# Self-attention pass: longer unrolled loop body, with the step count, bank rotation and group indexing that derive from it

A Trainium2 kernel in raw Bass, reviewed for correctness before it was run.

## The reference

~~~python
import numpy as np
import jax
import jax.numpy as jnp
def _softmax(x, axis=-1):
    return jax.nn.softmax(x, axis=axis)
def _gelu(x):
    return jax.nn.gelu(x, approximate=True)
def _silu(x):
    return jax.nn.silu(x)
def _sigmoid(x):
    return jax.nn.sigmoid(x)
def _layernorm(x, axis=-1, eps=1e-05):
    m = jnp.mean(x, axis=axis, keepdims=True)
    v = jnp.var(x, axis=axis, keepdims=True)
    return (x - m) / jnp.sqrt(v + eps)
def _scatter_add(tgt, idx, src, axis=0):
    return tgt.at[idx].add(src)
def _segment_sum(src, seg, n):
    return jax.ops.segment_sum(src, seg, n)
kernel_name = 'mk_pixart_seq_d2_seqx_r2_ecfdef'
def setup_inputs(seed: int=0):
    np.random.seed(seed)
    _w = jnp.asarray
    def _rec_inputs():
        import jax
        import jax.numpy as jnp
        _rk = jax.random.key(seed)
        x = -0.0003929 + 0.9999 * jax.random.normal(jax.random.fold_in(_rk, 1), (2, 2048, 512), jnp.float32)
        _lenS = 2048 - jax.random.randint(jax.random.fold_in(_rk, 7), (2,), 0, max(1, 2048 // 4) + 1, jnp.int32)
        _lenS2 = 77 - jax.random.randint(jax.random.fold_in(_rk, 8), (2,), 0, max(1, 77 // 4) + 1, jnp.int32)
        _ctx_1024P = jax.random.normal(jax.random.fold_in(_rk, 11), (2, 16, 512), jnp.float32)
        _ctx_1024c = jax.random.dirichlet(jax.random.fold_in(_rk, 511), 0.3 * jnp.ones((16,), jnp.float32), (2, 77))
        _ctx_1024t = jnp.einsum('bsk,bkd->bsd', _ctx_1024c, _ctx_1024P)
        _ctx_1024t = _ctx_1024t * jax.lax.rsqrt(jnp.mean(jnp.square(_ctx_1024t)) + 1e-12) * 0.953939
        ctx_1024 = -1.39393e-06 + 0.999914 * (_ctx_1024t + 0.3 * jax.random.normal(jax.random.fold_in(_rk, 611), (2, 77, 512), jnp.float32))
        cond_1024 = -0.00920427 + 1.00102 * jax.random.normal(jax.random.fold_in(_rk, 12), (2, 512), jnp.float32)
        return (x, ctx_1024, cond_1024)
    x, ctx_1024, cond_1024 = _rec_inputs()
    def _L0_xcond_setup():
        import jax, jax.numpy as jnp
        import numpy as np
        EPS = 1e-05
        def _ada_ln(x, c, W_ss, b_ss):
            mu = jnp.mean(x, axis=-1, keepdims=True)
            var = jnp.mean((x - mu) ** 2, axis=-1, keepdims=True)
            h = (x - mu) / jnp.sqrt(var + EPS)
            ss = jax.nn.silu(c) @ W_ss + b_ss
            scale, bias = jnp.split(ss, 2, axis=-1)
            return (1.0 + scale)[:, None, :] * h + bias[:, None, :]
        key = jax.random.key(seed)
        ks = jax.random.split(key, 12)
        B, Lq, Lkv, H = (8, 1024, 256, 512)
        s = 0.02
        return {'x_q': jax.random.normal(ks[0], (B, Lq, H), jnp.float32), 'x_kv': jax.random.normal(ks[1], (B, Lkv, H), jnp.float32), 't_vec': jax.random.normal(ks[2], (B, H), jnp.float32), 'Wq': jax.random.normal(ks[3], (H, H), jnp.float32) * s, 'bq': jnp.zeros((H,), jnp.float32), 'Wkv': jax.random.normal(ks[4], (H, 2 * H), jnp.float32) * s, 'bkv': jnp.zeros((2 * H,), jnp.float32), 'Wp': jax.random.normal(ks[5], (H, H), jnp.float32) * s, 'bp': jnp.zeros((H,), jnp.float32), 'Wss_q': jax.random.normal(ks[6], (H, 2 * H), jnp.float32) * s, 'bss_q': jnp.zeros((2 * H,), jnp.float32), 'Wss_kv': jax.random.normal(ks[7], (H, 2 * H), jnp.float32) * s, 'bss_kv': jnp.zeros((2 * H,), jnp.float32)}
    _L0_xcond_all = _L0_xcond_setup()
    _L0_xcond_in = {k: v for k, v in _L0_xcond_all.items() if k in ('Wq', 'bq', 'Wkv', 'bkv', 'Wp', 'bp', 'Wss_q', 'bss_q', 'Wss_kv', 'bss_kv')}
    del _L0_xcond_all
    def _L1_xcond_setup():
        import jax, jax.numpy as jnp
        import numpy as np
        EPS = 1e-06
        H = 16
        def layer_norm(x, gamma=None, beta=None):
            x32 = x.astype(jnp.float32)
            mu = jnp.mean(x32, axis=-1, keepdims=True)
            var = jnp.var(x32, axis=-1, keepdims=True)
            y = (x32 - mu) * jax.lax.rsqrt(var + EPS)
            if gamma is not None:
                y = y * gamma + beta
            return y.astype(x.dtype)
        def mha(q, k, v):
            B, Nq, C = q.shape
            d = C // H
            qh = q.reshape(B, Nq, H, d)
            kh = k.reshape(B, k.shape[1], H, d)
            vh = v.reshape(B, v.shape[1], H, d)
            scores = jnp.einsum('bqhd,bkhd->bhqk', qh, kh) / jnp.sqrt(jnp.asarray(d, q.dtype))
            attn = jax.nn.softmax(scores, axis=-1)
            out = jnp.einsum('bhqk,bkhd->bqhd', attn, vh)
            return out.reshape(B, Nq, C)
        key = jax.random.key(seed)
        ks = jax.random.split(key, 24)
        B, N, C, M, Cc = (4, 1024, 512, 512, 512)
        hid = 4 * C
        s = 0.02
        return {'x': jax.random.normal(ks[0], (B, N, C), jnp.float32), 'mod': jax.random.normal(ks[1], (B, C), jnp.float32), 'context': jax.random.normal(ks[2], (B, M, Cc), jnp.float32), 'ada_w': jax.random.normal(ks[3], (C, 6 * C), jnp.float32) * s, 'ada_b': jnp.zeros((6 * C,), jnp.float32), 'qkv_w': jax.random.normal(ks[4], (C, 3 * C), jnp.float32) * s, 'qkv_b': jnp.zeros((3 * C,), jnp.float32), 'self_o_w': jax.random.normal(ks[5], (C, C), jnp.float32) * s, 'self_o_b': jnp.zeros((C,), jnp.float32), 'norm2_g': jnp.ones((C,), jnp.float32), 'norm2_b': jnp.zeros((C,), jnp.float32), 'q_w': jax.random.normal(ks[6], (C, C), jnp.float32) * s, 'q_b': jnp.zeros((C,), jnp.float32), 'kv_w': jax.random.normal(ks[7], (Cc, 2 * C), jnp.float32) * s, 'kv_b': jnp.zeros((2 * C,), jnp.float32), 'cross_o_w': jax.random.normal(ks[8], (C, C), jnp.float32) * s, 'cross_o_b': jnp.zeros((C,), jnp.float32), 'mlp_w1': jax.random.normal(ks[9], (C, hid), jnp.float32) * s, 'mlp_b1': jnp.zeros((hid,), jnp.float32), 'mlp_w2': jax.random.normal(ks[10], (hid, C), jnp.float32) * s, 'mlp_b2': jnp.zeros((C,), jnp.float32)}
    _L1_xcond_all = _L1_xcond_setup()
    _L1_xcond_in = {k: v for k, v in _L1_xcond_all.items() if k in ('ada_w', 'ada_b', 'qkv_w', 'qkv_b', 'self_o_w', 'self_o_b', 'norm2_g', 'norm2_b', 'q_w', 'q_b', 'kv_w', 'kv_b', 'cross_o_w', 'cross_o_b', 'mlp_w1', 'mlp_b1', 'mlp_w2', 'mlp_b2')}
    del _L1_xcond_all
    return {'x': x, 'ctx_1024': ctx_1024, 'cond_1024': cond_1024, 'L0_xcond_Wq': _L0_xcond_in['Wq'], 'L0_xcond_bq': _L0_xcond_in['bq'], 'L0_xcond_Wkv': _L0_xcond_in['Wkv'], 'L0_xcond_bkv': _L0_xcond_in['bkv'], 'L0_xcond_Wp': _L0_xcond_in['Wp'], 'L0_xcond_bp': _L0_xcond_in['bp'], 'L0_xcond_Wss_q': _L0_xcond_in['Wss_q'], 'L0_xcond_bss_q': _L0_xcond_in['bss_q'], 'L0_xcond_Wss_kv': _L0_xcond_in['Wss_kv'], 'L0_xcond_bss_kv': _L0_xcond_in['bss_kv'], 'L1_xcond_ada_w': _L1_xcond_in['ada_w'], 'L1_xcond_ada_b': _L1_xcond_in['ada_b'], 'L1_xcond_qkv_w': _L1_xcond_in['qkv_w'], 'L1_xcond_qkv_b': _L1_xcond_in['qkv_b'], 'L1_xcond_self_o_w': _L1_xcond_in['self_o_w'], 'L1_xcond_self_o_b': _L1_xcond_in['self_o_b'], 'L1_xcond_norm2_g': _L1_xcond_in['norm2_g'], 'L1_xcond_norm2_b': _L1_xcond_in['norm2_b'], 'L1_xcond_q_w': _L1_xcond_in['q_w'], 'L1_xcond_q_b': _L1_xcond_in['q_b'], 'L1_xcond_kv_w': _L1_xcond_in['kv_w'], 'L1_xcond_kv_b': _L1_xcond_in['kv_b'], 'L1_xcond_cross_o_w': _L1_xcond_in['cross_o_w'], 'L1_xcond_cross_o_b': _L1_xcond_in['cross_o_b'], 'L1_xcond_mlp_w1': _L1_xcond_in['mlp_w1'], 'L1_xcond_mlp_b1': _L1_xcond_in['mlp_b1'], 'L1_xcond_mlp_w2': _L1_xcond_in['mlp_w2'], 'L1_xcond_mlp_b2': _L1_xcond_in['mlp_b2']}
def reference(x, ctx_1024, cond_1024, L0_xcond_Wq, L0_xcond_bq, L0_xcond_Wkv, L0_xcond_bkv, L0_xcond_Wp, L0_xcond_bp, L0_xcond_Wss_q, L0_xcond_bss_q, L0_xcond_Wss_kv, L0_xcond_bss_kv, L1_xcond_ada_w, L1_xcond_ada_b, L1_xcond_qkv_w, L1_xcond_qkv_b, L1_xcond_self_o_w, L1_xcond_self_o_b, L1_xcond_norm2_g, L1_xcond_norm2_b, L1_xcond_q_w, L1_xcond_q_b, L1_xcond_kv_w, L1_xcond_kv_b, L1_xcond_cross_o_w, L1_xcond_cross_o_b, L1_xcond_mlp_w1, L1_xcond_mlp_b1, L1_xcond_mlp_w2, L1_xcond_mlp_b2):
    import jax
    import jax.numpy as jnp
    def _L0_xcond_ref(x_q, x_kv, t_vec, Wq, bq, Wkv, bkv, Wp, bp, Wss_q, bss_q, Wss_kv, bss_kv):
        import jax, jax.numpy as jnp
        import numpy as np
        EPS = 1e-05
        def _ada_ln(x, c, W_ss, b_ss):
            mu = jnp.mean(x, axis=-1, keepdims=True)
            var = jnp.mean((x - mu) ** 2, axis=-1, keepdims=True)
            h = (x - mu) / jnp.sqrt(var + EPS)
            ss = jax.nn.silu(c) @ W_ss + b_ss
            scale, bias = jnp.split(ss, 2, axis=-1)
            return (1.0 + scale)[:, None, :] * h + bias[:, None, :]
        B, Lq, H = x_q.shape
        Lkv = x_kv.shape[1]
        nh = 16
        dh = H // nh
        xq = _ada_ln(x_q, t_vec, Wss_q, bss_q)
        xkv = _ada_ln(x_kv, t_vec, Wss_kv, bss_kv)
        q = (xq @ Wq + bq).reshape(B, Lq, nh, dh)
        kv = (xkv @ Wkv + bkv).reshape(B, Lkv, 2, nh, dh)
        k = kv[:, :, 0]
        v = kv[:, :, 1]
        scores = jnp.einsum('bqhd,bkhd->bhqk', q, k) / jnp.sqrt(jnp.float32(dh))
        attn = jax.nn.softmax(scores, axis=-1)
        out = jnp.einsum('bhqk,bkhd->bqhd', attn, v).reshape(B, Lq, H)
        return x_q + (out @ Wp + bp)
    def _L1_xcond_ref(x, mod, context, ada_w, ada_b, qkv_w, qkv_b, self_o_w, self_o_b, norm2_g, norm2_b, q_w, q_b, kv_w, kv_b, cross_o_w, cross_o_b, mlp_w1, mlp_b1, mlp_w2, mlp_b2):
        import jax, jax.numpy as jnp
        import numpy as np
        EPS = 1e-06
        H = 16
        def layer_norm(x, gamma=None, beta=None):
            x32 = x.astype(jnp.float32)
            mu = jnp.mean(x32, axis=-1, keepdims=True)
            var = jnp.var(x32, axis=-1, keepdims=True)
            y = (x32 - mu) * jax.lax.rsqrt(var + EPS)
            if gamma is not None:
                y = y * gamma + beta
            return y.astype(x.dtype)
        def mha(q, k, v):
            B, Nq, C = q.shape
            d = C // H
            qh = q.reshape(B, Nq, H, d)
            kh = k.reshape(B, k.shape[1], H, d)
            vh = v.reshape(B, v.shape[1], H, d)
            scores = jnp.einsum('bqhd,bkhd->bhqk', qh, kh) / jnp.sqrt(jnp.asarray(d, q.dtype))
            attn = jax.nn.softmax(scores, axis=-1)
            out = jnp.einsum('bhqk,bkhd->bqhd', attn, vh)
            return out.reshape(B, Nq, C)
        C = x.shape[-1]
        m = jax.nn.silu(mod) @ ada_w + ada_b
        shift_msa, scale_msa, gate_msa, shift_mlp, scale_mlp, gate_mlp = [c[:, None, :] for c in jnp.split(m, 6, axis=-1)]
        h = layer_norm(x)
        h = h * (1.0 + scale_msa) + shift_msa
        qkv = h @ qkv_w + qkv_b
        q, k, v = jnp.split(qkv, 3, axis=-1)
        h = mha(q, k, v) @ self_o_w + self_o_b
        x = x + h * gate_msa
        h = layer_norm(x, norm2_g, norm2_b)
        q = h @ q_w + q_b
        kv = context @ kv_w + kv_b
        k, v = jnp.split(kv, 2, axis=-1)
        h = mha(q, k, v) @ cross_o_w + cross_o_b
        x = x + h
        h = layer_norm(x)
        h = h * (1.0 + scale_mlp) + shift_mlp
        h = jax.nn.gelu(h @ mlp_w1 + mlp_b1) @ mlp_w2 + mlp_b2
        x = x + h * gate_mlp
        return x
    x = _L0_xcond_ref(x, ctx_1024, cond_1024, L0_xcond_Wq, L0_xcond_bq, L0_xcond_Wkv, L0_xcond_bkv, L0_xcond_Wp, L0_xcond_bp, L0_xcond_Wss_q, L0_xcond_bss_q, L0_xcond_Wss_kv, L0_xcond_bss_kv)
    x = _L1_xcond_ref(x, cond_1024, ctx_1024, L1_xcond_ada_w, L1_xcond_ada_b, L1_xcond_qkv_w, L1_xcond_qkv_b, L1_xcond_self_o_w, L1_xcond_self_o_b, L1_xcond_norm2_g, L1_xcond_norm2_b, L1_xcond_q_w, L1_xcond_q_b, L1_xcond_kv_w, L1_xcond_kv_b, L1_xcond_cross_o_w, L1_xcond_cross_o_b, L1_xcond_mlp_w1, L1_xcond_mlp_b1, L1_xcond_mlp_w2, L1_xcond_mlp_b2)
    return x
_drawn_inputs = setup_inputs
def setup_inputs(seed=0):
    import zlib
    import numpy as np
    out = dict(_drawn_inputs(seed))
    spreads = {'L0_xcond_bq': (0.0, 2.0),
     'L0_xcond_bkv': (0.0, 0.1),
     'L0_xcond_bp': (0.0, 0.1),
     'L0_xcond_bss_q': (0.0, 0.8),
     'L0_xcond_bss_kv': (0.0, 0.343),
     'L1_xcond_ada_b': (0.0, 0.1),
     'L1_xcond_qkv_b': (0.0, 0.606),
     'L1_xcond_self_o_b': (0.0, 0.28),
     'L1_xcond_norm2_g': (1.0, 0.6),
     'L1_xcond_norm2_b': (0.0, 0.8),
     'L1_xcond_q_b': (0.0, 2.0),
     'L1_xcond_kv_b': (0.0, 0.1),
     'L1_xcond_cross_o_b': (0.0, 0.1),
     'L1_xcond_mlp_b1': (0.0, 0.545),
     'L1_xcond_mlp_b2': (0.0, 0.276)}
    factors = {'L0_xcond_Wq': 6.137, 'L0_xcond_Wss_q': 8.0, 'L1_xcond_qkv_w': 2.687, 'L1_xcond_q_w': 6.68}
    for name, (base, spread) in spreads.items():
        noise = np.random.default_rng([zlib.crc32(name.encode()), seed]).standard_normal(out[name].shape)
        drawn = base * np.exp(spread * noise) if base else spread * noise
        out[name] = jnp.asarray(drawn.astype(out[name].dtype))
    for name, factor in factors.items():
        out[name] = (out[name] * factor).astype(out[name].dtype)
    return out
~~~

## The kernel before

This version passed the check below.

Parts that the change does not touch are left out, as marked.

~~~python
from contextlib import ExitStack
import numpy as np
import concourse.bass as bass
from concourse import mybir
F32 = mybir.dt.float32
F32R = mybir.dt.float32r
ALU = mybir.AluOpType
ACT = mybir.ActivationFunctionType
AX = mybir.AxisListType
P = 128
B, T, C = 2, 2048, 512
S = 77
HEADS, DH = 16, 32
HID = 4 * C
KT = C // P
HT = HID // P
W = 512
CHUNKS = T // W
TT = W // P
GH = P // DH
GROUPS = HEADS // GH
SCALE = DH ** -0.5
PARTS = [(0, 0), (0, 1), (1, 0)]
DMA = 16
MODS = (2 + 2 + 6 + 1) * KT
# ... lines 26 to 29 left out
class Weights:
    def __init__(self, nc, ctx, name, shape):
        self.raw = ctx.enter_context(nc.sbuf_tensor(name, [P] + shape, F32))
# ... lines 33 to 36 left out
def conditioning(nc, d, mod, gates, kv, preload):
    NS, NA = 2 * C // P, 6 * C // P
    with nc.cleanup_on_exit(), ExitStack() as ctx:
        sb = lambda n, s, t=F32: ctx.enter_context(nc.sbuf_tensor("cn_" + n, s, t))
        sem = lambda n: nc.alloc_semaphore("cn_" + n)
        ps = ctx.enter_context(nc.psum_tensor("cn_ps", [P, 8, W], F32))
# ... lines 43 to 75 left out
        SMALL = 15
        GROUPS_OF_MODS = [(0, [0, 1, 2, 3]), (4, [0, 1, 2, 3]), (8, [0, 1])]
# ... lines 78 to 250 left out
class Split:
    def __init__(self, nc, ctx, name, shape):
        self.hi = ctx.enter_context(nc.sbuf_tensor(name + "_hi", [P] + shape, F32R))
        self.raw = ctx.enter_context(nc.sbuf_tensor(name, [P] + shape, F32))
        self.lo = nc.alloc_sbuf_tensor_at(name + "_lo", [P] + shape, F32R, offset=nc.sbuf_base - 4 * int(np.prod(shape)))
def cross_pass(nc, d, name, x_in, x_out, own, k_in, v_in, q_mid, norm_q, norm_u, q_bias, b_out, u_out, raw, preload):
    N = B * CHUNKS
    G = GROUPS
    UNITS = GROUPS * TT
    KE = S + 1
    NW = raw.raw.shape[1]
    W_Q, W_O = NW - 2, NW - 1
    XR = 3
    HR = GH
    UR = 4 if own is None else 3
    place = lambda n: (n // CHUNKS, n % CHUNKS)
    has = lambda n: 0 <= n < N
    SLOTS = range(-2, N + 3)
    if own is None:
        PROJECTIONS = (("out", -1, 0), ("out", -1, 1), ("out", -1, 2), ("out", -1, 3), ("query", 1, 0), ("query", 1, 1), ("query", 1, 2), ("query", 1, 3))
        TURNS = ((2, -2, 2), (2, -2, 3), (1, 1, 0), (1, 1, 1), (1, 1, 2), (1, 1, 3), (2, -1, 0), (2, -1, 1))
    else:
        PROJECTIONS = (("own", 1, 1), ("own", 1, 2), ("own", 1, 3), ("out", -1, 0), ("out", -1, 1), ("out", -1, 2), ("out", -1, 3), ("query", 1, 0), ("query", 1, 1), ("query", 1, 2), ("query", 1, 3), ("own", 2, 0))
        TURNS = ((2, -2, 2), (2, -2, 3), (1, 1, 0), (1, 1, 1), (1, 1, 2), (1, 1, 3), (2, -1, 0), (2, -1, 1))
# ... lines 275 to 278 left out
    with nc.cleanup_on_exit(), ExitStack() as ctx:
        sb = lambda n, s, t=F32: ctx.enter_context(nc.sbuf_tensor(f"{name}_{n}", s, t))
        sem = lambda n: nc.alloc_semaphore(f"{name}_{n}")
        sm = ctx.enter_context(nc.psum_tensor(name + "_sm", [P, 2, W], F32))
        tr = ctx.enter_context(nc.psum_tensor(name + "_tr", [P, 2, W], F32))
        acc = ctx.enter_context(nc.psum_tensor(name + "_acc", [P, W], F32))
        pp = ctx.enter_context(nc.psum_tensor(name + "_pp", [P, 2, W], F32))
        pt = ctx.enter_context(nc.psum_tensor(name + "_pt", [P, W], F32))
# ... lines 287 to 1276 left out
                for tt in range(TT):
                    ins = pool.tensor_tensor(x[:, n % XR, tt], x[:, n % XR, tt], brow[:, n // CHUNKS], ALU.add)
                ins.then_inc(own_biased, 1)
            def own_rest(n, t):
                pool.wait_ge(own_hi, n * KT + t + 1)
                pool.tensor_tensor(oi.lo[:, t], oi.raw[:, t], oi.hi[:, t].bitcast(F32), ALU.subtract).then_inc(own_lo, 1)
            def rest(which, n, t):
                pool.wait_ge(turn_read[which], n * KT + t + 1)
                part, r = (us, t) if which == 1 else (ut, (n * KT + t) % UR)
                pool.tensor_tensor(part.lo[:, r], part.raw[:, r], part.hi[:, r].bitcast(F32), ALU.subtract).then_inc(u_lo[which - 1], 1)
            def shares(n, g):
                number = n * G + g
                pool.wait_ge(inv_done, number + 1)
                for qt in range(TT):
                    pool.tensor_tensor(e[:, number % 2, qt, :, 0:S], e[:, number % 2, qt, :, 0:S],
                                       inv[:, number % 2, qt].unsqueeze(2).to_broadcast([P, GH, S]), ALU.mult).then_inc(norm_done, 1)
            def slot(m):
                if own is None:
                    if has(m - 2):
                        rest(2, m - 2, 0)
                        rest(2, m - 2, 1)
                        rest(2, m - 2, 2)
                        rest(2, m - 2, 3)
                    if has(m):
                        shares(m, 0)
                    if has(m + 1):
                        add_row(m + 1)
                        rest(1, m + 1, 0)
                    if has(m):
                        shares(m, 1)
                    if has(m + 1):
                        rest(1, m + 1, 1)
                        rest(1, m + 1, 2)
                        rest(1, m + 1, 3)
                    if has(m - 1):
                        normalise(m - 1, 0)
                        normalise(m - 1, 1)
                        normalise(m - 1, 2)
                        normalise(m - 1, 3)
                    if has(m):
                        shares(m, 2)
                        shares(m, 3)
                else:
                    if has(m):
                        rest(1, m, 0)
                    if has(m - 1):
                        shares(m - 1, 2)
                    if has(m):
                        rest(1, m, 1)
                        rest(1, m, 2)
                        rest(1, m, 3)
                    if has(m - 2):
                        normalise(m - 2, 0)
                        normalise(m - 2, 1)
                        normalise(m - 2, 2)
                        normalise(m - 2, 3)
                    if has(m + 1):
                        own_rest(m + 1, 0)
                        own_rest(m + 1, 1)
                        own_rest(m + 1, 2)
                        own_rest(m + 1, 3)
                    if has(m - 1):
                        shares(m - 1, 3)
                    if has(m + 1):
                        add_own_row(m + 1)
                    if has(m - 2):
                        rest(2, m - 2, 0)
                        rest(2, m - 2, 1)
                    if has(m):
                        shares(m, 0)
                    if has(m - 2):
                        rest(2, m - 2, 2)
                        rest(2, m - 2, 3)
                    if has(m):
                        shares(m, 1)
                    if has(m + 1):
                        add_row(m + 1)
            pool.wait_ge(small_in, DMA * len(small))
            if own is not None:
                pool.tensor_tensor(brow[:], brow[:], grow[:], ALU.mult).then_inc(rows_done, 1)
                pool.wait_ge(rows_done, 1)
            for m in SLOTS:
                slot(m)
def dense_pass(nc, d, name, u_in, heads, values, raw):
    N = B * CHUNKS
    NM = KT * len(heads)
    TILES = NM + TT
    RING = 4
    place = lambda n: (n // CHUNKS, n % CHUNKS)
    with nc.cleanup_on_exit(), ExitStack() as ctx:
        sb = lambda n, s, t=F32: ctx.enter_context(nc.sbuf_tensor(f"{name}_{n}", s, t))
        sem = lambda n: nc.alloc_semaphore(f"{name}_{n}")
        pp = ctx.enter_context(nc.psum_tensor(name + "_pp", [P, RING, W], F32))
        w_part_hi = sb("w", [P, len(heads) + 1, KT, C], F32R)
        us = sb("us", [P, 2, 2, KT, W], F32R)
        out = sb("out", [P, RING, 2, W], F32R)
        vout = sb("vout", [P, 2, C])
        pbias = sb("pbias", [P, NM])
        vrow = sb("vrow", [P, C])
        small_in, w_hi, w_lo = sem("small_in"), sem("w_hi"), sem("w_lo")
        u_loaded = [sem("u_loaded0"), sem("u_loaded1")]
        done, hi_done, freed = sem("done"), sem("hi_done"), sem("freed")
        out_stored = [sem(f"out_stored{r}") for r in range(RING)]
        v_stored = [sem("v_stored0"), sem("v_stored1")]
        block = ctx.enter_context(nc.Block())
        @block.sync
        def _(sp):
            def load_u(n):
                b, i = place(n)
                if n >= 2:
                    sp.wait_ge(done, (n - 1) * TILES)
                for part in range(2):
                    sp.dma_start(us[:, n % 2, part].bitcast(F32), u_in[part, b, :, i * W:(i + 1) * W].rearrange("(t p) w -> p t w", p=P)
                                 ).then_inc(u_loaded[n % 2], DMA)
            load_u(0)
            with nc.allow_non_contiguous_dma(reason="short vectors, once"):
                for h, (bias, _) in enumerate(heads):
                    sp.dma_start(pbias[:, h * KT:(h + 1) * KT], column(bias)).then_inc(small_in, DMA)
                sp.dma_start(vrow[:], values[0].partition_broadcast(P)).then_inc(small_in, DMA)
            load_u(1)
            for n in range(N):
                b, i = place(n)
                for t in range(TILES):
                    sp.wait_ge(freed, n * TILES + t + 1)
                    if t < NM:
                        sp.dma_start(heads[t // KT][1][:, b, t % KT * P:(t % KT + 1) * P, i * W:(i + 1) * W].rearrange("s p w -> p s w"),
                                     out[:, t % RING].bitcast(F32)).then_inc(out_stored[t % RING], DMA)
                    else:
                        sp.dma_start(values[1][b, i * W + (t - NM) * P:i * W + (t - NM + 1) * P], vout[:, t % 2]).then_inc(v_stored[t % 2], DMA)
                if n + 2 < N:
                    load_u(n + 2)
            for r in range(RING):
                sp.wait_ge(out_stored[r], DMA * (N * NM // RING))
            for r in range(2):
                sp.wait_ge(v_stored[r], DMA * (N * TT // 2))
        @block.tensor
        def _(pe):
            w = lambda k, part: raw.lo[:, k] if part else w_part_hi[:, k]
            for n in range(N):
                pe.wait_ge(u_loaded[n % 2], 2 * DMA * (n // 2 + 1))
                for t in range(TILES):
                    number = n * TILES + t
                    if n == 0 and t % KT == 0:
                        pe.wait_ge(w_lo, t // KT + 1)
                    if number >= RING:
                        pe.wait_ge(freed, number - RING + 1)
                    for k in range(KT):
                        for s, (pm, pw) in enumerate(PARTS):
                            weight = w(t // KT, pw)[:, k]
                            if t < NM:
                                lhs, rhs = weight[:, t % KT * P:(t % KT + 1) * P], us[:, n % 2, pm, k]
                            else:
                                lhs, rhs = us[:, n % 2, pm, k, (t - NM) * P:(t - NM + 1) * P], weight
                            mm = pe.matmul(pp[:, number % RING], lhs, rhs, start=(k == 0 and s == 0), stop=(k == KT - 1 and s == 2))
                    mm.then_inc(done, 1)
        @block.scalar
        def _(act):
            for k in range(len(heads) + 1):
                act.activation(w_part_hi[:, k], raw.raw[:, k], ACT.Copy).then_inc(w_hi, 1)
            act.wait_ge(small_in, DMA * (len(heads) + 1))
            for n in range(N):
                for t in range(NM):
                    act.wait_ge(done, n * TILES + t + 1)
                    if n * NM + t >= RING:
                        act.wait_ge(out_stored[t % RING], DMA * ((n * NM + t) // RING))
                    act.activation(out[:, t % RING, 0], pp[:, (n * TILES + t) % RING], ACT.Identity, bias=pbias[:, t:t + 1]).then_inc(hi_done, 1)
        @block.vector
        def _(dve):
            for k in range(len(heads) + 1):
                dve.wait_ge(w_hi, k + 1)
                dve.tensor_tensor(raw.lo[:, k], raw.raw[:, k], w_part_hi[:, k].bitcast(F32), ALU.subtract).then_inc(w_lo, 1)
            dve.wait_ge(small_in, DMA * (len(heads) + 1))
            for n in range(N):
                for t in range(TILES):
                    bank = pp[:, (n * TILES + t) % RING]
                    if t < NM:
                        dve.wait_ge(hi_done, n * NM + t + 1)
                        dve.scalar_tensor_tensor(out=out[:, t % RING, 1], in0=bank, scalar=pbias[:, t:t + 1],
                                                 in1=out[:, t % RING, 0].bitcast(F32), op0=ALU.add, op1=ALU.subtract).then_inc(freed, 1)
                    else:
                        dve.wait_ge(done, n * TILES + t + 1)
                        if n * TT + t - NM >= 2:
                            dve.wait_ge(v_stored[t % 2], DMA * ((n * TT + t - NM) // 2))
                        dve.tensor_tensor(vout[:, t % 2], bank, vrow[:], ALU.add).then_inc(freed, 1)
def attention(nc, d, name, q_in, k_in, v_in, o_out, keys, preload):
    NKT = -(-keys // P)
    KR = keys // NKT
    KC = -(-keys // W)
    KW = keys // KC
    KE = KW + KW % 2
    if KC > 1:
        UNITS = [(h, [qt], kc) for h in range(GH) for qt in range(TT) for kc in range(KC)]
    else:
        UNITS = [(h, list(range(TT)), 0) for h in range(GH)]
    U = len(UNITS)
    QR = 4
    ER = 4
    POOLED = [t for t in range(NKT - 2) if t % 3 != 2] if NKT > 2 else []
    ADDS = max(len(POOLED) - 1, 0)
    STEPS = B * GROUPS * CHUNKS
    BODY = 2 * CHUNKS
    TURN_KT = max(NKT - 3, 0)
    TURN = GH * (TURN_KT + 1)
    HEAD = 14 if NKT > 1 else U
    TILES = GH * NKT + 1
    RING = 3
    LATE = 1 if NKT > 1 else 2
    DIVIDE_AT = (6, 8, 32) if NKT > 1 else range(4)
    SETUP = 2 + KW % 2
    with nc.cleanup_on_exit(), ExitStack() as ctx:
        sb = lambda n, s, t=F32: ctx.enter_context(nc.sbuf_tensor(f"{name}_{n}", s, t))
        sem = lambda n: nc.alloc_semaphore(f"{name}_{n}")
        sm = ctx.enter_context(nc.psum_tensor(name + "_sm", [P, RING, W], F32))
        st = ctx.enter_context(nc.psum_tensor(name + "_st", [P, RING, W], F32))
        acc = ctx.enter_context(nc.psum_tensor(name + "_acc", [P, 2, W], F32))
        ident = sb("ident", [P, P])
        mask = sb("mask", [P, GH])
        ones = sb("ones", [P, DH])
        q = sb("q", [P, QR, GH, W], F32R)
        k = sb("k", [P, 2, GH, KC * KE], F32R)
        v = sb("v", [P, 2, NKT, P])
        e = sb("e", [P, ER, GH, W])
        if POOLED:
            esum = sb("esum", [P, GH, W])
        peak = sb("peak", [P, U])
        top = sb("top", [P, GH * TT])
        neg_hi = sb("neg_hi", [P, GH * TT], F32R)
        neg = sb("neg", [P, TT, P])
        rows = sb("rows", [P, 2, W])
        sums = sb("sums", [P, 2, 2, W])
        den_t = sb("den_t", [P, W])
        inv = sb("inv", [P, W // DH])
        inv_b = sb("inv_b", [P, W])
        inv_t = sb("inv_t", [P, 2, W])
        o = sb("o", [P, 2, W])
        small_in, set_up, act_set_up, pool_set_up = sem("small_in"), sem("set_up"), sem("act_set_up"), sem("pool_set_up")
        q_loaded = [sem(f"q_loaded{r}") for r in range(QR)]
        rows_ready = [sem(f"rows_ready{r}") for r in range(QR)]
        k_loaded, v_loaded = [sem("k_loaded0"), sem("k_loaded1")], [sem("v_loaded0"), sem("v_loaded1")]
        unit_done, unit_read = sem("unit_done"), sem("unit_read")
        top_done, neg_done, neg_ready = sem("top_done"), sem("neg_done"), sem("neg_ready")
        score_done, score_read, tile_used, e_added = sem("score_done"), sem("score_read"), sem("tile_used"), sem("e_added")
        divided, acc_read, scaled, spread = sem("divided"), sem("acc_read"), sem("scaled"), sem("spread")
        DIVIDES = 3 if NKT > 1 else 4
        o_stored = [sem("o_stored0"), sem("o_stored1")]
        passed, preloaded = sem("passed"), sem("preloaded")
        block = ctx.enter_context(nc.Block())
        def exists(i, j):
            return not isinstance(i, int) or 0 <= BODY * i + j < STEPS
        def place(kt, h):
            return GH * kt + h + (GH * kt + h >= TURN)
        def number(i, j, p):
            return (BODY * i + j) * TILES + p + (p < TURN or exists(i, j + 1))
        def turned(i, j):
            return number(i, j - 1, TURN) if j else 0
        def bank_free(engine, i, j, p):
            near = p < 2 or (TURN < p <= TURN + RING and not exists(i, j + 1))
            engine.wait_ge(score_read, number(i, j, p) + near)
        def bank_of_unit(j, u):
            return (j % BODY + u) % RING
        def units_of_step(i, j):
            units = [(j + 1, u) for u in range(HEAD, U)] + [(j + 2, u) for u in range(HEAD)]
            return [(m, u) for m, u in units if exists(i, m)]
        def run(engine, step, first, late):
            for j in range(first):
                step(0, j)
            with engine.Fori(0, STEPS // BODY - 1) as i:
                for j in range(first, BODY + first):
                    step(i, j)
            for j in range(first, BODY + late):
                step(STEPS // BODY - 1, j)
        @block.sync
        def _(sp):
            for dst, src in ((ident[:], d["ident"]), (mask[:], d["mask"])):
                sp.dma_start(dst, src).then_inc(small_in, DMA)
            for s in o_stored:
                sp.sem_inc(s, DMA)
            def load_q(i, j):
                for row, part in enumerate((0, 0, 1)):
                    src = q_in[part].rearrange("b (g h r) t -> (b g) r h t", g=GROUPS, h=GH)
                    sp.dma_start(q[row * DH:(row + 1) * DH, j % QR].bitcast(F32),
                                 src[2 * i + j // CHUNKS, :, :, j % CHUNKS * W:(j % CHUNKS + 1) * W]
                                 ).then_inc(q_loaded[j % QR], DMA)
            def load_k(i, g):
                for row, part in enumerate((0, 1, 0)):
                    src = k_in[part].rearrange("b (g h r) t -> (b g) r h t", g=GROUPS, h=GH)
                    sp.dma_start(k[row * DH:(row + 1) * DH, g % 2, :, 0:keys].bitcast(F32),
                                 src[2 * i + g]).then_inc(k_loaded[g % 2], DMA)
            def load_v(i, g):
                sp.dma_start(v[0:KR, g % 2], v_in[(i + g // 2) // 2, :, bass.ds(((i + g // 2) % 2 * 2 + g % 2) * P, P)].rearrange("(t p) c -> p t c", p=KR)
                             ).then_inc(v_loaded[g % 2], DMA)
            def spread_rows(i, j):
                sp.wait_ge(score_read, turned(i, j) + 3)
                sp.dma_start(q[3 * DH:P, j % QR].bitcast(F32), rows[3 * DH:P, j % 2].unsqueeze(1).to_broadcast([DH, GH, W])
                             ).then_inc(rows_ready[j % QR], DMA)
            def store_o(i, j):
                sp.wait_ge(scaled, BODY * i + j + 3)
                sp.sem_inc(passed, 1)
                dst = o_out.rearrange("b (g p) t -> (b g) p t", p=P)
                sp.dma_start(dst[2 * i + j // CHUNKS, :, j % CHUNKS * W:(j % CHUNKS + 1) * W],
                             o[:, j % 2]).then_inc(o_stored[j % 2], DMA)
            def step(i, j):
                if exists(i, j - 1) and exists(i, j + QR - 1):
                    sp.wait_ge(score_done, (BODY * i + j) * TILES + 1)
                    sp.sem_inc(passed, 1)
                if exists(i, j + QR - 1):
                    load_q(i, j + QR - 1)
                if j % CHUNKS == 0 and exists(i, j + CHUNKS):
                    load_k(i, j // CHUNKS + 1)
                    if exists(i, j - 1):
                        sp.wait_ge(tile_used, (BODY * i + j) * NKT + ER)
                        sp.sem_inc(passed, 1)
                    load_v(i, j // CHUNKS + 1)
                if exists(i, j - LATE - 1):
                    store_o(i, j - LATE - 1)
                if exists(i, j + 1):
                    spread_rows(i, j + 1)
                if isinstance(i, int) and i > 0 and 0 <= j - (BODY - QR) < len(preload):
                    sp.dma_start(*preload[j - (BODY - QR)]).then_inc(preloaded, DMA)
            load_q(0, 0)
            load_k(0, 0)
            load_v(0, 0)
            for j in range(1, QR - 1):
                load_q(0, j)
            spread_rows(0, 0)
            run(sp, step, LATE + 1, LATE + 1)
            for s in o_stored:
                sp.wait_ge(s, DMA * (STEPS // 2 + 1))
            sp.wait_ge(preloaded, DMA * len(preload))
        @block.tensor
        def _(pe):
            def score_unit(i, j, u):
                n, g = BODY * i + j, j // CHUNKS
                h, tiles, kc = UNITS[u]
                if u == 0:
                    pe.wait_ge(q_loaded[j % QR], 3 * DMA * (BODY // QR * i + j // QR + 1))
                    if j % CHUNKS == 0:
                        pe.wait_ge(k_loaded[g % 2], 3 * DMA * (i + g // 2 + 1))
                pe.wait_ge(unit_read, n * U + u + (j % BODY == 0 and u < 2))
                for x, qt in enumerate(tiles):
                    mm = pe.matmul(sm[:, bank_of_unit(j, u), x * KE:(x + 1) * KE], q[0:3 * DH, j % QR, h, qt * P:(qt + 1) * P],
                                   k[0:3 * DH, g % 2, h, kc * KE:(kc + 1) * KE], start=True, stop=True)
                mm.then_inc(unit_done, 1)
            def turn_peaks(i, j):
                pe.wait_ge(neg_ready, 2 * (BODY * i + j + 1))
                if j:
                    bank_free(pe, i, j - 1, TURN)
                for qt in range(TT):
                    mm = pe.transpose(st[:, TURN % RING if j else 0, qt * P:(qt + 1) * P], neg[:, qt], ident[:])
                mm.then_inc(score_done, 1)
            def score_tile(i, j, kt, h):
                g = j // CHUNKS
                if kt == 0 and h == 0:
                    pe.wait_ge(rows_ready[j % QR], DMA * (BODY // QR * i + j // QR + 1))
                    if j % CHUNKS == 0:
                        pe.wait_ge(act_set_up, 1)
                        pe.wait_ge(pool_set_up, 1)
                bank_free(pe, i, j, place(kt, h))
                pe.matmul(st[0:KR, place(kt, h) % RING], k[:, g % 2, h, kt * P:kt * P + KR],
                          q[:, j % QR, h], start=True, stop=True).then_inc(score_done, 1)
            def weigh(i, j, kt):
                n, g = BODY * i + j, j // CHUNKS
                if kt == 0:
                    pe.wait_ge(acc_read, n + 1)
                    if j % CHUNKS == 0:
                        pe.wait_ge(v_loaded[g % 2], DMA * (i + g // 2 + 1))
                pe.wait_ge(score_read, number(i, j, place(kt, GH - 1)) + 3)
                for h in range(GH):
                    rows = slice(h * DH, (h + 1) * DH)
                    mm = pe.matmul(acc[rows, 0], v[0:KR, g % 2, kt, rows], e[0:KR, (j * NKT + kt) % ER, h],
                                   start=(kt == 0), stop=(kt == NKT - 1), tile_position=(0, h * DH))
                if kt in POOLED:
                    mm.then_inc(tile_used, 1)
            def add_up(i, j, kt):
                if kt in POOLED:
                    return
                first = min(t for t in range(NKT) if t not in POOLED)
                operands = [e[0:KR, (j * NKT + kt) % ER]]
                if POOLED and kt == NKT - 1:
                    pe.wait_ge(e_added, (BODY * i + j + 1) * ADDS)
                    operands.append(esum)
                for x, operand in enumerate(operands):
                    for h in range(GH):
                        mm = pe.matmul(acc[h * DH:(h + 1) * DH, 1], ones[0:KR], operand[:, h], start=(kt == first),
                                       stop=(kt == NKT - 1 and x == len(operands) - 1), tile_position=(0, h * DH))
                mm.then_inc(tile_used, 1)
            def step(i, j):
                turn = exists(i, j + 1)
                units = units_of_step(i, j)
                given, scores = 0, 0
                if NKT == 1 and exists(i, j - 1):
                    weigh_tiles(i, j - 1, [0])
                for kt in range(NKT):
                    for h in range(GH):
                        if exists(i, j):
                            score_tile(i, j, kt, h)
                        scores += 1
                        while given < len(units) and given * GH * NKT < scores * U:
                            score_unit(i, *units[given])
                            given += 1
                        if NKT > 1 and h == 1:
# ... lines 1678 to 1834 left out
def mlp(nc, d, u_in, x_in, gate, out):
    with nc.cleanup_on_exit(), ExitStack() as ctx:
        raw1 = Weights(nc, ctx, "mlp_raw1", [KT, HID])
        raw2 = Weights(nc, ctx, "mlp_raw2", [HT, C])
        sb = lambda n, s, t=F32: ctx.enter_context(nc.sbuf_tensor("mlp_" + n, s, t))
        sem = lambda n: nc.alloc_semaphore("mlp_" + n)
        ph = ctx.enter_context(nc.psum_tensor("mlp_ph", [P, 4, W], F32))
        py = ctx.enter_context(nc.psum_tensor("mlp_py", [P, TT, W], F32))
# ... lines 1843 to 1866 left out
        NP = len(pieces)
        raw_in = [sem(f"raw_in{k}") for k in range(NP)]
        SMALL = 1 + 2 * B
# ... lines 1870 to 1996 left out
def build(nc, d, out):
    def dram(name, shape, t=F32):
        return nc.dram_tensor("s_" + name, shape, t, kind="Internal").ap()
# ... lines 2000 to 2010 left out
    with nc.sbuf_tensor("mod", [P, MODS, B], F32) as mod:
# ... lines 2012 to 2028 left out
def kernel(**inputs):
# ... lines 2030 to 2037 left out
    d = {k[3:]: nc.dram_tensor(k, a.shape, mybir.dt.from_np(a.dtype), kind="ExternalInput").ap() for k, a in arrays.items()}
    out = nc.dram_tensor("out", (B, T, C), F32, kind="ExternalOutput").ap()
# ... lines 2040 to 2043 left out
~~~

## The change

The attention pass runs its 32 steps as a short prologue, a hardware loop whose body is unrolled over `BODY` steps, and an unrolled tail. The change doubles `BODY` from two head groups (8 steps) to four (16 steps). The loop then makes one trip instead of three, so fewer loop boundaries interrupt the software pipeline. The arithmetic of each step is meant to stay the same.

~~~diff
--- before.py
+++ after.py
@@ -1473,9 +1473,9 @@
     ER = 4
     POOLED = [t for t in range(NKT - 2) if t % 3 != 2] if NKT > 2 else []
     ADDS = max(len(POOLED) - 1, 0)
     STEPS = B * GROUPS * CHUNKS
-    BODY = 2 * CHUNKS
+    BODY = 4 * CHUNKS
     TURN_KT = max(NKT - 3, 0)
     TURN = GH * (TURN_KT + 1)
     HEAD = 14 if NKT > 1 else U
     TILES = GH * NKT + 1
~~~

## The check

The check is the build for the chip, then a run in the instruction-level simulator with its race detector on. The run must end, and the outputs must be finite and agree with the reference within bounds. The ways it can end:

A. it passes
B. a data race: two accesses to the same memory (SBUF, PSUM or DRAM) that nothing orders, a PSUM bank conflict among them
C. a semaphore race: a wait that different increments can meet, or an increment or clear that is not ordered with a wait and can change what the wait sees
D. deadlock or hang: instructions wait on each other for ever, whether the build finds the cycle, the simulator stops, or the run times out
E. NaN or inf turns up in an output or on the way
F. wrong values: finite, but they differ from the reference by more than the check allows
G. a read of memory that was never written or still holds another tile's data, or an access out of bounds
H. the build refuses the kernel: no space, an operand or instruction that the hardware rules do not allow, or a check of the builder such as low-precision accumulation
I. the chip stops the program with an error

## The review, before the run

Numbers: `CHUNKS` = 4, `STEPS` = 2·4·4 = 32, `BODY` goes from 8 to 16, and `Fori(0, STEPS // BODY - 1)` goes from three trips to one. The tail then runs with `i` = 1. For 2048 keys, `NKT` = 16, `KC` = 4, `U` = 4·4·4 = 64, `RING` = 3 and `HEAD` = 14.

**1. PSUM ring `sm` (least trusted).** PE writes the bank `(j % BODY + u) % RING`. The vector-side peak reduction presumably reads it and raises `unit_read`. The guard is `pe.wait_ge(unit_read, n * U + u + (j % BODY == 0 and u < 2))`.
- At n = 0, u = 1 must pass on a value of 2 and u = 3 must wait for unit 0. So the semaphore starts at 2, and a wait for g means that unit g−3 has been read. The extra 1 raises this to unit g−2.
- The rotation restarts at every multiple of `BODY`. With 8, the last unit before the restart sits in bank (7+63)%3 = 1 and the one before it in bank 0. The new units 0 and 1 go to banks 0 and 1, each last used two units earlier, so the extra 1 is exact.
- With 16, unit (15,63), global 1023, sits in bank (15+63)%3 = 0. Unit (16,0), global 1024, also goes to bank 0. Its wait is 16·64+0+1 = 1025, which proves only that unit 1022 was read. The read of unit 1023 from bank 0 is not ordered before the new matmul into bank 0; an extra 2 would be needed.
- Nothing else on PE closes this. `units_of_step` puts 50 units of step 15 before unit (16,0) in step 14. `turn_peaks`, whose `neg_ready` wait would order the reads, stands at tile `TURN` = 56. `bank_free` waits on `score_read`, which counts another ring.
- The Trainium skill (PSUM — Partial Sum Buffer) says that two engines on one bank and quadrant at once are a collision, which the hardware does not arbitrate.

**2. `k` and `v` loads.** `pe.wait_ge(k_loaded[g % 2], 3 * DMA * (i + g // 2 + 1))` assumes one load per parity per body. There are now two.
- At i = 1, j = 4 (step 20, g = 1) it waits for 96, but the slot's third load completes at 144. At j = 8 it waits for 144 instead of 192.
- `v_loaded` in `weigh` has the same form and the same shortfall.
- The `q_loaded` wait concerns other DMAs. The `k_loaded` and `v_loaded` waits alone therefore do not order these reads after the loads, but that is later in the run.

**3. Group indices.** `src[2 * i + j // CHUNKS, ...]` in `load_q`, `src[2 * i + g]` in `load_k` and `dst[2 * i + ...]` in `store_o` fix two groups per body.
- In the tail, outputs go to groups 2..5 instead of 4..7, so groups 6 and 7 of `o_out` are never written.
- From step 21, q is loaded from group 3 while k holds group 5.
- `load_v` uses `(i + g // 2)` and is wrong in the same way.
- Wrong values and an unwritten DRAM read would follow, but only after the unordered accesses.

**Checked and found sound.**
- `q_loaded` and `rows_ready` use `BODY // QR`, which scales.
- `number`, `turned`, the `score_done` waits and the sync queue's `tile_used` wait use `BODY * i + j`.
- The `st` ring restarts each step through `place`, with 65 tiles per step, and does not depend on `BODY`.
- `e` is indexed by `(j * NKT + kt) % ER`, and 16·16 is a multiple of 4. `o[:, j % 2]` keeps its parity.
- The preload window in the tail is j = 12..17, six slots as before.
- 32 is divisible by 16, and each `o_stored` still gets 16 stores plus its seed.
- The visible wrong waits are too low, never too high, so no deadlock appears. The loop-indexed DRAM accesses stay at index 5 or below, which is in bounds. SBUF and PSUM sizes do not change, and no operand shape does.

With i = 0 every `i`-scaled expression is still right, and the ring rotates without a break through step 15. The first fault on the timeline is the bank 0 reuse at unit (16,0), issued during step 14, where the race detector should object.

Chances: A 1, B 87, C 3, D 1, E 1, F 4, G 1, H 1, I 1.

Forecast: B.

## The result

The version failed with a data race.

~~~text
PsumBankConflict: PSUM bank conflict (core 0): PE WRITE(a2_sm) and the earlier DVE READ(a2_sm) both use PSUM bank 0, partitions 0-31, and nothing orders them: the earlier instruction is DVE instruction #1894 and engine PE is only synchronized with DVE instructions through #1893. Two engines may not access one 2048-byte PSUM bank within the same 32-partition quadrant at the same time, reads included and whether or not their bytes overlap (here partitions 0-127 on DVE and 0-127 on PE): the bank is one single-ported RAM per partition and the hardware does not arbitrate. On trn2 the NEFF runs to completion and NRT reports TRAINIUM_NC_ERROR_TYPE_PSUM_COLLISION (NRT_EXEC_COMPLETED_WITH_ERR, code 1004), a colliding read can return corrupted data and a colliding Activation or DVE write is mostly dropped; measured for every pairing of a PE write, an Activation read or write and a DVE read or write in one block, clean across quadrants and across banks. Order the two with a semaphore wait, or put them on different banks. (neuron-cc's scheduler fences such pairs, in a pass concourse does not run; Tile serializes the accesses to each PSUM bank.)
Prior Instruction I-28382 : DVE TensorReduce wait:S[a2_unit_done]>=1024 out=[dt.float32@a2_peak_set+63:[[64, 128], [1, 1]]] in=[dt.float32@a2_sm_set:[[1536, 128], [512, 1], [1, 512]]] op=AluOpType.max axis=AxisListType.X  update:S[a2_unit_read]++1
Current Instruction I-14582 :  PE Matmult wait:S[a2_unit_read]>=1025 out=[dt.float32@a2_sm_set:[[1536, 128], [1, 512]]] in=[dt.float32r@a2_k_set:[[16384, 96], [1, 512]], dt.float32r@a2_q_set:[[8192, 96], [1, 128]]] start_tensor_calc=True stop_tensor_calc=True tile_size=(128, 128) tile_position=(0, 0)  update:S[a2_unit_done]++1
~~~

## The repair

A later version passed the same check. Against the failing version:

~~~diff
--- before.py
+++ after.py
@@ -1468,19 +1468,19 @@
         UNITS = [(h, [qt], kc) for h in range(GH) for qt in range(TT) for kc in range(KC)]
     else:
         UNITS = [(h, list(range(TT)), 0) for h in range(GH)]
     U = len(UNITS)
     QR = 4
     ER = 4
     POOLED = [t for t in range(NKT - 2) if t % 3 != 2] if NKT > 2 else []
     ADDS = max(len(POOLED) - 1, 0)
     STEPS = B * GROUPS * CHUNKS
-    BODY = 4 * CHUNKS
+    BODY = STEPS
     TURN_KT = max(NKT - 3, 0)
     TURN = GH * (TURN_KT + 1)
     HEAD = 14 if NKT > 1 else U
     TILES = GH * NKT + 1
     RING = 3
     LATE = 1 if NKT > 1 else 2
     DIVIDE_AT = (6, 8, 32) if NKT > 1 else range(4)
     SETUP = 2 + KW % 2
     with nc.cleanup_on_exit(), ExitStack() as ctx:
@@ -1532,25 +1532,20 @@
         def bank_free(engine, i, j, p):
             near = p < 2 or (TURN < p <= TURN + RING and not exists(i, j + 1))
             engine.wait_ge(score_read, number(i, j, p) + near)
         def bank_of_unit(j, u):
             return (j % BODY + u) % RING
         def units_of_step(i, j):
             units = [(j + 1, u) for u in range(HEAD, U)] + [(j + 2, u) for u in range(HEAD)]
             return [(m, u) for m, u in units if exists(i, m)]
         def run(engine, step, first, late):
-            for j in range(first):
+            for j in range(STEPS + late):
                 step(0, j)
-            with engine.Fori(0, STEPS // BODY - 1) as i:
-                for j in range(first, BODY + first):
-                    step(i, j)
-            for j in range(first, BODY + late):
-                step(STEPS // BODY - 1, j)
         @block.sync
         def _(sp):
             for dst, src in ((ident[:], d["ident"]), (mask[:], d["mask"])):
                 sp.dma_start(dst, src).then_inc(small_in, DMA)
             for s in o_stored:
                 sp.sem_inc(s, DMA)
             def load_q(i, j):
                 for row, part in enumerate((0, 0, 1)):
                     src = q_in[part].rearrange("b (g h r) t -> (b g) r h t", g=GROUPS, h=GH)
@@ -1585,19 +1580,19 @@
                     load_k(i, j // CHUNKS + 1)
                     if exists(i, j - 1):
                         sp.wait_ge(tile_used, (BODY * i + j) * NKT + ER)
                         sp.sem_inc(passed, 1)
                     load_v(i, j // CHUNKS + 1)
                 if exists(i, j - LATE - 1):
                     store_o(i, j - LATE - 1)
                 if exists(i, j + 1):
                     spread_rows(i, j + 1)
-                if isinstance(i, int) and i > 0 and 0 <= j - (BODY - QR) < len(preload):
+                if 0 <= j - (BODY - QR) < len(preload):
                     sp.dma_start(*preload[j - (BODY - QR)]).then_inc(preloaded, DMA)
             load_q(0, 0)
             load_k(0, 0)
             load_v(0, 0)
             for j in range(1, QR - 1):
                 load_q(0, j)
             spread_rows(0, 0)
             run(sp, step, LATE + 1, LATE + 1)
             for s in o_stored:
~~~

## Which parts matter

Each of these was run through the same check:

- only the part of the repair at lines 1477 to 1477 (from `BODY = 4 * CHUNKS`) of the failing version: was refused by the build ("AssertionError: Invalid bounds: 0, -1 /   line 2024, in build: attention(nc, d, "a2", q, k, v, o, T, load) /   line 1548, in attention: @block.sync")
- only the part of the repair at lines 1541 to 1547 (from `for j in range(first):`) of the failing version: failed with a data race, as before
- only the part of the repair at lines 1594 to 1594 (from `if isinstance(i, int) and i > 0 and 0 <= j - (BODY - QR) < len(preload`) of the failing version: failed with a data race, as before
- the repair without its part at lines 1477 to 1477 (from `BODY = 4 * CHUNKS`) of the failing version: failed with a data race, as before
- the repair without its part at lines 1541 to 1547 (from `for j in range(first):`) of the failing version: was refused by the build ("AssertionError: Invalid bounds: 0, -1 /   line 2024, in build: attention(nc, d, "a2", q, k, v, o, T, load) /   line 1548, in attention: @block.sync")
- the repair without its part at lines 1594 to 1594 (from `if isinstance(i, int) and i > 0 and 0 <= j - (BODY - QR) < len(preload`) of the failing version: deadlocked ("DeadlockException: Deadlock detected! / simulate(): machine quiescent with 5 timeline(s) still parked — deadlock: /   core 0 I-31662: parked on SemWait { wait: SyncWait { sync_type: semaphore, id: 132, ant_name: Some("a2_preloaded"), wait_mode: sem_ge_imm, wait_value: Some(48), wait_reg: None }, receive_overhead_ns: 0 }")

## Why

**The fault.** Three lines together decide when PE may write a bank of `sm` again:

- `return (j % BODY + u) % RING` picks the bank.
- `pe.wait_ge(unit_read, n * U + u + (j % BODY == 0 and u < 2))` guards the write.
- `BODY = 4 * CHUNKS` sets where the rotation restarts.

For this pass `U` = 64 and `RING` = 3. Since 64 leaves remainder 1 on division by 3, `j + u` goes on without a break from the last unit of one step to the first of the next. Only the restart at `j % BODY == 0` breaks the sequence. The added 1 for `u < 2` is the allowance for that break.

With the old `BODY` of 8 the allowance is exact. Units 62 and 63 of step 7 use banks 0 and 1, and units 0 and 1 of step 8 use banks 0 and 1 again. Each of these two banks comes back after two units, and the added 1 covers a distance of two.

With `BODY` of 16, unit 63 of step 15 uses bank (15 + 63) % 3 = 0. Unit 0 of step 16 uses bank (0 + 0) % 3 = 0. The bank now comes back after one unit, so one more read has to be awaited.

**The message.** The earlier DVE instruction waits for `a2_unit_done` >= 1024 and writes `a2_peak_set+63`. It is therefore the read of unit 63 of step 15, which is number 1023. The PE instruction waits for `a2_unit_read` >= 1025, which is 16·64 + 0 + 1: unit 0 of step 16. Both address offset 0 of `a2_sm_set`, which is bank 0. PE is synchronised only through DVE #1893, and the read is #1894. A start value of 2 for `unit_read` fits this, since number 1023's read would then raise it to 1026. The lines that set the start value are left out.

**The repair.** `BODY = STEPS` makes `BODY` 32, so `j % BODY` is 0 only at step 0. The rotation then never restarts between steps, every bank comes back after three units, and the plain wait covers that. This cures the fault; it does not hide it.

The rewritten `run` does not remove the race. Alone it leaves `BODY` at 16 and failed with a data race as before, although `i` is then always 0. Leaving out only the `BODY` line also failed with a data race. The rewrite is needed because `Fori(0, STEPS // BODY - 1)` becomes an empty loop, which the build refuses with "Invalid bounds: 0, -1".

The preload condition has nothing to do with the race either. With `i` always 0, `i > 0` is never true, so the sync queue never issues the DMAs that raise `preloaded`. In code order those DMAs stand inside `step`, ahead of `sp.wait_ge(preloaded, DMA * len(preload))` at the end of the same queue. That wait for 48 parks for ever, as the run without this part showed.

**Not settled.** The failing version has further lines that assume two groups per body, among them `3 * DMA * (i + g // 2 + 1)` and `src[2 * i + g]`. By the arithmetic they go wrong at `i` = 1, but the run stopped earlier. With `i` always 0 they are right again. With `unit_read` starting at 2, an allowance of 2 in place of the 1 at the restart would order this one pair (not run). It would leave those lines as they are.

## On a chip

Yes, it could do harm: a PE write and a DVE read of one bank and quadrant are not ordered, and the Trainium skill (PSUM — Partial Sum Buffer) and the tool message both say that such a collision ends with status 1004 and can give the reader wrong data. Here that reader computes the softmax peaks. Whether the two accesses would overlap in time on a given run is not shown.

## The review in hindsight

The review was right in both letter and cause. The deciding step was to work out the bank on both sides of the restart with the new number: "unit (15,63), global 1023, sits in bank (15+63)%3 = 0" and unit (16,0) in bank 0 again. It then compared that distance of one unit with the wait of 1025. The message names the same bank, the same wait of 1025 and the same pair of engines.

Doing the same sum for `BODY` = 8 first showed why the added 1 had been enough. The review also looked for another wait on PE that could have ordered the pair, and found `turn_peaks` too late in the step. Its further findings on the load counts and group indices agree with the code, but no run reached them.

## What to carry to other kernels

When an unroll factor changes, recompute every ring index taken modulo that factor at the point where it restarts. The distance between two uses of a slot there depends on the factor's remainder by the ring length, and a hand-set allowance in a wait that fitted the old remainder may be too small for the new one. Then look for constants that silently stand for the old factor, such as `2 * i`, and for conditions on the loop index such as `i > 0`. In the runs above such a condition, left in place after the loop was removed, led to a deadlock.
